# A change to a kernel

A Trainium2 kernel in raw Bass. Each change is traced through the code before it is run; then its result is given, and at the end why.

## The inputs

From the reference program:

~~~python
kernel_name = 'mk_flamingo_gated_d1_seqx_r4_c8bf11'
~~~

The reference program's inputs, by name, type and shape:

~~~text
x: float32 [4, 512, 512]
itok_BxS_13_99985: int32 [4, 512]
ctx_2048: float32 [4, 512, 512]
g_xattn: float32 [1]
g_ffn: float32 [1]
L0_ffn_ln1_w: float32 [512]
L0_ffn_ln2_w: float32 [512]
L0_ffn_Wq: float32 [512, 512]
L0_ffn_Wk: float32 [512, 512]
L0_ffn_Wv: float32 [512, 512]
L0_ffn_Wo: float32 [512, 512]
L0_ffn_A: float32 [512, 16]
L0_ffn_B: float32 [16, 2048]
L0_ffn_W_in_base: float32 [2048, 512]
L0_ffn_W_up_base: float32 [2048, 512]
L0_ffn_W_down: float32 [512, 2048]
~~~

## The kernel

This version passes the check below. Parts that the changes do not touch are left out, as marked.

~~~python
from contextlib import ExitStack
import concourse.bass as bass
from concourse import mybir
F32 = mybir.dt.float32
F32R = mybir.dt.float32r
I32 = mybir.dt.int32
ALU = mybir.AluOpType
ACT = mybir.ActivationFunctionType
AXX = mybir.AxisListType.X
P = 128
NB, S, D = 4, 512, 512
T = NB * S
DT = D // P
TT = S // P
NT = T // P
E = 4
PER_EXPERT = 25000 // E
ITEMS = T // P + E - 1
EW = DT * D
H, HD, R = 16, 32, 16
QH = P // HD
NQ = H // QH
F = 2048
NCH = F // P
CW = 2 * DT * P
LN_EPS, RMS_EPS = 1e-5, 1e-6
MASKED = -1e30
SCALE = float(HD) ** -0.5
MOD_SCALE = 0.1
HI, LO = 0, 1
Q_LO, Q_HI, K_HI, K_LO = range(4)
GATE, UP, YS, QKB, ATT = (0, 6), (3, 7), (1, 2, 4, 5), 3, 7
SCORE = {3: (0, 0, 0), 2: (1, 0, 512), 0: (1, 384, 896), 1: (2, 0, 1024)}
ROWS = (0, 3, 6, 7)
FIRST_ROWS = (0, 1, 2, 3)
FIRST_QK = (6, 3)
VALUES, LOW_RANK = (6, 4), 5
TURNED = {0: (4, 0, 0), 1: (5, 0, 512), 3: (5, 384, 896), 2: (6, 0, 1024)}
PACKED = 1280
NORM_DVE, NORM_ACT, NORM_POOL = 3, 0, (1, 2)
TURN_ORDER = (2, 1, 3, 0)
TURNED_BANKS = ((6, 256, 1024), (5, 512, 512), (4, 512, 0))
COPY_AT = {(0, 0): (1, 1), (0, 2): (2, 0), (1, 0): (2, 1), (1, 2): (3, 0), (2, 0): (3, 1)}
WEIGHTS_AT = {(0, 0): (2, 1), (0, 2): (3, 0), (1, 0): (3, 1)}
PART_OF = {2: 1, 1: 2, 3: 2, 0: 3}
RING = (12, 13, 14, 15, 0, 1, 2, 3)
NS = len(RING)
GROUPS = ((0,), (1, 2), (3, 4), (5, 6), (7, 8, 9), (10, 11, 12, 13), (14, 15, 16, 17, 18))
GROUP_OF = {i: g for g, items in enumerate(GROUPS) for i in items}
IC = 20
FIRST_ITEMS = TT + E - 1
OC_PARTS = 4
K_LN = 2 * TT + (13 + 12) + TT
NORM_AT = 4
UP_PARTS = 6
UP_FROM = H - 1 - UP_PARTS
PARTS = ((HI, HI), (LO, HI), (HI, LO))
def build(nc, x, ids, wexp, wov, amat, bmat, ln, gates, wqk, wmlp, out):
    ctx = ExitStack()
    with ctx:
        def sb(name, shape, dt=F32):
            return ctx.enter_context(nc.sbuf_tensor(name, shape, dt))
        def sem(name):
            return ctx.enter_context(nc.semaphore(name))
        res = nc.dram_tensor("residual", [T, D], F32).ap()
        ys = nc.dram_tensor("y_rows", [T + P, D], F32).ap()
# ... lines 67 to 74 left out
        vp = flat[:, 6656:6656 + TT * H * R].rearrange("p (t h r) -> p t h r", t=TT, h=H)
# ... lines 76 to 79 left out
        def carve(start, n):
            return wrf[:, start:start + n]
# ... lines 82 to 84 left out
        VS = QH * 2 * R
# ... lines 86 to 91 left out
        hT = sb("hT", [P, 2, DT, S], F32R)
# ... lines 93 to 98 left out
        apad = sb("apad", [P, DT, P], F32R)
# ... lines 100 to 168 left out
        haT, att_low, att_sum, zrow = xi[0:R, :], ysb[0:R, :], act_sb[0:R, :], sil[0:R, :]
        bank = [ctx.enter_context(nc.psum_tensor(f"bank{k}", [P, 512], F32)) for k in range(8)]
# ... lines 171 to 187 left out
        y_done, y_copied, y_stored = sem("y_done"), sem("y_copied"), sem("y_stored")
# ... lines 189 to 191 left out
        vp_done, vpa_ok, vpb_ok = sem("vp_done"), sem("vpa_ok"), sem("vpb_ok")
        ha_done, ha_low, ha_ok = sem("ha_done"), sem("ha_low"), sem("ha_ok")
        wq_hi, wq_lo = sem("wq_hi"), sem("wq_lo")
        qk_done, qk_hi, qk_lo = sem("qk_done"), sem("qk_hi"), sem("qk_lo")
        stk = [sem(f"stk{k}") for k in range(2)]
        vst_hi, vst_lo = sem("vst_hi"), sem("vst_lo")
        s_done, nb_ok, exp_ok = sem("s_done"), sem("nb_ok"), sem("exp_ok")
# ... lines 199 to 203 left out
        cg_hi, cg_lo, cd_hi, cd_lo = (sem(n) for n in ("cg_hi", "cg_lo", "cd_hi", "cd_lo"))
# ... lines 205 to 208 left out
        def prob_rows(par, qt):
            at = SCORE[qt][2]
            return prob[par][:, at:at + P * (qt + 1)]
        def gu_view(cols):
            return cols.rearrange("p (m d f) -> p m d f", m=2, d=DT)
        def loads_of(b, c):
            half = c // 2
            return b * (16 * NCH // 2) + half * 16 + 16
        def ring(i):
            return big[:, RING[i % NS], :]
        def landings(i):
            return 16 * (i // NS + 1)
        def expert_raw(e):
            return stream[:, e, :] if e < 2 else wstage[:, e - 2, :]
# ... lines 223 to 229 left out
            def load_expert(e):
                sp.dma_start(expert_raw(e), wexp[:, e, :]).then_inc(exp_in[e], 16)
# ... lines 232 to 249 left out
            def load_y(b):
                rows = y_tiles[bass.ds(b, 1)]
                sp.wait_ge(hb_turned, b * TT)
                sp.dma_start(hb, rows).then_inc(y_in, 16)
            def load_chunk(b, c, par, first=False):
                if not first:
                    sp.wait_ge(cg_lo, b * NCH + c - 1)
                sp.dma_start(stream[:, par, 0:CW], wmlp[:, bass.ds(c, 1), 0:CW]).then_inc(cg_in[par], 16)
                if not first:
                    sp.wait_ge(cd_lo, b * NCH + c - 1)
                sp.dma_start(stream[:, par, CW:CW + D], wmlp[:, bass.ds(c, 1), CW:CW + D]).then_inc(cd_in[par], 16)
# ... lines 261 to 274 left out
            def load_x(b):
                rows = x_tiles[bass.ds(b, 1)]
                sp.wait_ge(p_turned, b * (H * 3))
                sp.dma_start(x1, rows).then_inc(x1_in, 16)
            def store_residual(b):
                rows = res_tiles[bass.ds(b, 1)]
                sp.wait_ge(ln_own, (b + 1) * K_LN)
                sp.dma_start(rows, x1).then_inc(res_out, 16)
            def load_residual(b, first=False):
                rows = res_tiles[bass.ds(b, 1)]
                if not first:
                    sp.wait_ge(out_in, b * 16)
                sp.dma_start(xt, rows).then_inc(res_in, 16)
            def load_next(b):
                for par in range(2):
                    cols = wmlp[:, par:par + 1, :]
                    sp.wait_ge(cg_lo, b * NCH + NCH - 1 + par)
                    sp.dma_start(stream[:, par, 0:CW], cols[:, :, 0:CW]).then_inc(cg_in[par], 16)
                    sp.wait_ge(cd_lo, b * NCH + NCH - 1 + par)
                    sp.dma_start(stream[:, par, CW:CW + D], cols[:, :, CW:CW + D]).then_inc(cd_in[par], 16)
            def store_before(b):
                rows = out_tiles[bass.ds(b - 1, 1)]
                sp.wait_ge(fin_out, b + 1)
                sp.dma_start(rows, xt).then_inc(out_in, 16)
            def batch(b, more, first=False):
                for j in range(2):
                    load_stack(b, 0, j)
                if not first:
                    store_before(b)
                for j in range(2, QH):
                    load_stack(b, 0, j)
                if not first:
                    load_residual(b)
                for q in range(1, NQ):
                    for j in range(QH):
                        load_stack(b, q, j)
                if more:
                    load_y(b + 1)
                    load_x(b + 1)
                with sp.Fori(1, NCH // 2) as c2:
                    for par in range(2):
                        load_chunk(b, c2 * 2 + par, par)
                if more:
                    store_residual(b + 1)
                if more:
                    load_next(b)
                else:
                    for tt in range(TT):
                        sp.wait_ge(fin_out, b + 2 + tt)
                        sp.dma_start(out_tiles[b, :, tt, :], xt[:, tt, :]).then_inc(out_in, 16)
# ... lines 325 to 366 left out
            def weights_high(b, q, which):
                pool.wait_ge(qk_done, (b * NQ + q - 1) * 2 + which + 1)
                g.tensor_copy(wqs[:, HI, which, :, :], wqk_v[:, which, :, q * P:q * P + P]).then_inc(wq_hi, 1)
            def weights_low(b, q, which):
                pool.wait_ge(wq_hi, (b * NQ + q) * 2 + which + 1)
                g.tensor_tensor(wqs[:, LO, which, :, :], wqk_v[:, which, :, q * P:q * P + P],
                                wqs[:, HI, which, :, :].bitcast(F32), ALU.subtract).then_inc(wq_lo, 1)
            def gather(i):
                if i >= NS:
                    pool.wait_ge(xn_ok, i - NS + 1)
                elif RING[i] < 8:
                    pool.wait_ge(woa_ok, DT)
                g.indirect_dma_start(ring(i), None, x[0:T, :],
                                     bass.IndirectOffsetOnAxis(ap=gidx[:, i:i + 1], axis=0)).then_inc(row_in[i % NS], 16)
            def scatter(i):
                pool.wait_ge(y_copied, i + 1)
                g.indirect_dma_start(ys, bass.IndirectOffsetOnAxis(ap=sidx[:, i:i + 1], axis=0),
                                     ysb[:, :], None).then_inc(y_stored, 16)
            def turn(i):
                for k in range(NS + 2 if i else NS, NS + 3):
                    if i + k < ITEMS:
                        gather(i + k)
                scatter(i)
# ... lines 390 to 420 left out
            def normalise(n):
                pool.wait_ge(rr_ok, n + 1)
                for qt in NORM_POOL:
                    rows = prob_rows(n % 2, qt)
                    g.tensor_scalar(rows, rows, rr[:, n % 2, qt:qt + 1], None, ALU.mult).then_inc(pn_pool, 1)
# ... lines 426 to 442 left out
        def _(pe):
# ... lines 444 to 457 left out
            def out_products(ct):
                for dt in range(DT):
                    mm = pe.matmul(bank[1][:, ct * R:ct * R + R],
                                   wo_raw[:, dt * D + ct * P:dt * D + ct * P + P], araw[:, dt, :],
                                   start=dt == 0, stop=dt == DT - 1)
                mm.then_inc(woa_ok, 1)
            def value_products(dt):
                for ct in range(DT):
                    mm = pe.matmul(bank[2 + dt // 2][:, 256 * (dt % 2) + 64 * ct:256 * (dt % 2) + 64 * ct + 64],
                                   wv_raw[:, ct * D + dt * P:ct * D + dt * P + P],
                                   bd[:, ct, :, :].rearrange("p h r -> p (h r)"), start=True, stop=True)
                mm.then_inc(vw_mm, 1)
# ... lines 470 to 485 left out
            XB, HB, AB, YB = 4, 5, 6, 7
            wflat = wr
            def turn_x(i, first=False):
                pe.wait_ge(xn_ok, i + 1)
                if not first:
                    pe.wait_ge(xt_lo, i)
                for k in range(DT):
                    mm = pe.transpose(bank[XB][:, k * P:k * P + P], xi[:, k * P:k * P + P], ident[:, :])
                mm.then_inc(x_turned, 1)
            def first_product(w, i, first=False):
                pe.wait_ge(xt_lo, i + 1)
                if not first:
                    pe.wait_ge(h_gated, i)
                split_product(bank[HB][:, :], lambda p, k: xTs[:, p, k * P:k * P + P],
                              lambda p, k: wflat[:, p, bass.ds(w + k * D, D)], DT).then_inc(h_done, 1)
            def turn_act(i, first=False):
                pe.wait_ge(h_gated, i + 1)
                if not first:
                    pe.wait_ge(at_lo, i)
                for k in range(DT):
                    mm = pe.transpose(bank[AB][:, k * P:k * P + P], act_sb[:, k * P:k * P + P], ident[:, :])
                mm.then_inc(a_turned, 1)
            def second_product(w, i, first=False):
                pe.wait_ge(at_lo, i + 1)
                if not first:
                    pe.wait_ge(y_copied, i)
                split_product(bank[YB][:, :], lambda p, k: aTs[:, p, k * P:k * P + P],
                              lambda p, k: wflat[:, p, bass.ds(w + k * D, D)], DT).then_inc(y_done, 1)
            def weight_of(i):
                return pe.value_load(itab[0:1, bass.ds(i, 1)], min_val=0, max_val=(E - 1) * EW)
            def own_expert(e):
                pe.wait_ge(exp_hi, e + 1)
                pe.wait_ge(exp_lo, e + 1)
                return e * EW
# ... lines 520 to 538 left out
            turn_act(E)
            def turn_rows(b, tiles, to=ROWS):
                pe.wait_ge(hb_ok, b * TT + TT)
                for dt in tiles:
                    for tt in range(TT):
                        mm = pe.transpose(bank[to[dt]][:, tt * P:tt * P + P], hb[:, tt, dt * P:dt * P + P],
                                          ident[:, :])
                    mm.then_inc(hb_turned, 1)
            def item_step(i):
                first_product(weight_of(i), i)
                turn_x(i + 1)
                second_product(weight_of(i - 1), i - 1)
                turn_act(i)
# ... lines 552 to 561 left out
            second_product(weight_of(last - 1), last - 1)
            turn_act(last)
            second_product(weight_of(last), last)
            pe.wait_ge(apad_ok, 1)
            pe.wait_ge(const_ok, 5)
            def project(b, q, which, to=QKB, half=None):
                n = b * NQ + q
                if half != 1:
                    pe.wait_ge(wq_lo, n * 2 + which + 1)
                    if q:
                        pe.wait_ge(qk_lo, n * 2 + which)
                tiles = DT if half is None else DT // 2
                at = tiles if half == 1 else 0
                mm = split_product(bank[to][:, :], lambda p, k: wqs[:, p, which, at + k, :],
                                   lambda p, k: hT[:, p, at + k, :], tiles,
                                   start=half != 1, stop=half != 0, skip=half is not None)
                if half != 0:
                    mm.then_inc(qk_done, 1)
            def score_rows(par, qt, start):
                bk, col, _ = SCORE[qt]
                w = P * (qt + 1)
                pe.matmul(bank[bk][:, col:col + w], stack[:, par, 0, qt * P:qt * P + P],
                          stack[:, par, 1, 0:w], start=start, stop=False, skip_group_check=True)
            def mask(bk, at, n):
                pe.matmul(bank[bk][:, at:at + P * n], identr[:, :], maskr[:, 0:P * n],
                          start=False, stop=True, skip_group_check=True).then_inc(s_done, 1)
            def scores_last(n, par, loads, first=False):
                pe.wait_ge(stk[par], loads)
                if not first:
                    pe.wait_ge(exp_ok, n * 4 - 3)
                score_rows(par, 3, True)
                mask(0, 3 * P, 1)
            def scores_middle(n, par, first=False):
                if not first:
                    pe.wait_ge(exp_ok, n * 4 - 1)
                score_rows(par, 2, True)
                score_rows(par, 0, False)
                mask(1, 2 * P, 2)
            def scores_second(n, par, first=False):
                if not first:
                    pe.wait_ge(exp_ok, n * 4)
                score_rows(par, 1, True)
                mask(2, P, 1)
            def scores(n, par, loads, first=False):
                scores_last(n, par, loads, first)
                scores_middle(n, par, first)
                scores_second(n, par, first)
            def turn(n, par, kt, qt):
                bk, col, _ = TURNED[kt]
                src = SCORE[qt][2] + kt * P
                mm = pe.transpose(bank[bk][:, col + (qt - kt) * P:col + (qt - kt) * P + P],
                                  prob[par][:, src:src + P], ident[:, :])
                if qt == TT - 1 and kt != 1:
                    mm.then_inc(p_turned, 1)
            def turn_tiles(n, par, kt, first=False):
                if not first and kt != 3:
                    pe.wait_ge(pt_lo, (n - 1) * 3 + PART_OF[kt])
                for qt in range(kt, TT):
                    turn(n, par, kt, qt)
            def wait_probs(n):
                pe.wait_ge(pn_ok, n + 1)
                pe.wait_ge(pn_act, n + 1)
                pe.wait_ge(pn_pool, (n + 1) * len(NORM_POOL))
            def stack_loads(b, head):
                return (b * (H // 2) + head // 2) * 48 + 48
            def project_part(b, head):
                q, j = head // QH, head % QH
                if q < NQ - 2:
                    project(b, q + 2, j // 2, half=j % 2)
            def head_step(b, q, j):
                n = (b * NQ + q) * QH + j
                head, other = q * QH + j, (j + 1) % 2
                def attend(kt, part):
                    _, _, at = TURNED[kt]
                    at_row = 64 * (j // 2) + R * (j % 2)
                    return pe.matmul(bank[ATT][0:3 * R, kt * P:S], vst[:, q % 2, kt, at_row:at_row + 3 * R],
                                     pts[:, j % 2, part, at:at + S - kt * P], start=head == 0 and kt == 0 and part == HI, stop=False,
                                     skip_group_check=True)
                if j == 0:
                    pe.wait_ge(vst_lo, b * NQ + q + 1)
                if head < H - 1:
                    wait_probs(n + 1)
                    for kt in TURN_ORDER:
                        turn_tiles(n + 1, other, kt)
                if head < H - 3:
                    pe.wait_ge(exp_ok, (n + 3) * 4 - 1)
                    score_rows(other, 2, True)
                    score_rows(other, 0, False)
                if head < H - 1:
                    first, second, third, last = (0, 1, 3, 2) if head == 0 else TURN_ORDER
                    attend(first, HI)
                    if head < H - 3:
                        mask(1, 2 * P, 2)
                        pe.wait_ge(exp_ok, (n + 3) * 4)
                        score_rows(other, 1, True)
                        mask(2, P, 1)
                    attend(first, LO)
                    for kt in (second, third):
                        attend(kt, HI)
                        attend(kt, LO)
                    attend(last, HI)
                    project_part(b, head + 1)
                    if head >= UP_FROM:
                        if head == UP_FROM:
                            pe.wait_ge(qk_lo, (b + 1) * (NQ * 2))
                            pe.wait_ge(cg_hi, b * NCH + 1)
                            pe.wait_ge(cg_lo, b * NCH + 1)
                        up_part(0, head - UP_FROM)
                    if head < H - 4:
                        scores_last(n + 4, j % 2, stack_loads(b, head + 4))
                    attend(last, LO).then_inc(pv_done, 1)
                else:
                    for kt in TURN_ORDER:
                        if kt != 3:
                            pe.wait_ge(pt_lo, n * 3 + PART_OF[kt])
                        attend(kt, HI)
                        mm = attend(kt, LO)
                    mm.then_inc(pv_done, 1)
            def gate_product(par):
                split_product(bank[GATE[par]][:, :], lambda p, k: wch[:, par, p, k * P:k * P + P],
                              lambda p, k: hT[:, p, k, :], DT, stop=False)
            def modulate(par):
                pe.matmul(bank[GATE[par]][:, :], bchunk[:, par, :], zst[:, :], start=False,
                          stop=True).then_inc(g_done, 1)
            def up_product(par):
                split_product(bank[UP[par]][:, :], lambda p, k: wch[:, par, p, (DT + k) * P:(DT + k) * P + P],
                              lambda p, k: hT[:, p, k, :], DT).then_inc(u_done, 1)
            def up_part(par, part):
                n = DT * len(PARTS) // UP_PARTS
                for i in range(part * n, part * n + n):
                    k, (pl, pr) = i // len(PARTS), PARTS[i % len(PARTS)]
                    mm = pe.matmul(bank[UP[par]][:, :], wch[:, par, pl, (DT + k) * P:(DT + k) * P + P],
                                   hT[:, pr, k, :], start=i == 0, stop=i == DT * len(PARTS) - 1,
                                   skip_group_check=True)
                if part == UP_PARTS - 1:
                    mm.then_inc(u_done, 1)
            def gate_up(b, c, par):
                n = b * NCH + c
                pe.wait_ge(cg_hi, n + 1)
                pe.wait_ge(cg_lo, n + 1)
                pe.wait_ge(gu_ok, n - 1)
                gate_product(par)
                modulate(par)
                up_product(par)
            def down(b, c, par, by_tile=False, first=False):
                n = b * NCH + c
                pe.wait_ge(gu_lo, n + 1)
                pe.wait_ge(cd_lo, n + 1)
                for tt in range(TT):
                    mm = split_product(bank[YS[tt]][:, :], lambda p, k: actr[:, par, p, tt * P:tt * P + P],
                                       lambda p, k: wch[:, par, p, CW:CW + D], 1, start=first, stop=False, skip=True)
                    if by_tile or tt == TT - 1:
                        mm.then_inc(d_done, 1)
            def values(tiles):
                for tt in tiles:
                    mm = split_product(bank[VALUES[tt // 2]][:, 256 * (tt % 2):256 * (tt % 2) + 256],
                                       lambda p, k: hT[:, p, k, tt * P:tt * P + P],
                                       lambda p, k: vw[:, p, k, :], DT)
                mm.then_inc(vp_done, 1)
            def batch(b, more):
                pe.wait_ge(ht_lo, b * 4 + 4)
                project(b, 0, 0, FIRST_QK[0])
                pe.wait_ge(y_copied, ITEMS)
                project(b, 0, 1, FIRST_QK[1])
                pe.wait_ge(fin_out, b + 1)
                for k in range(DT):
                    for part in (HI, LO):
                        mm = pe.matmul(bank[LOW_RANK][:, :], apad[:, k, :], hT[:, part, k, :],
                                       start=k == 0 and part == HI, stop=k == DT - 1 and part == LO)
                mm.then_inc(ha_done, 1)
                pe.wait_ge(qk_lo, b * (NQ * 2) + 1)
                values((0, 1))
                pe.wait_ge(qk_lo, b * (NQ * 2) + 2)
                scores(b * H, 0, stack_loads(b, 0), first=True)
                project(b, 1, 0)
                scores(b * H + 1, 1, stack_loads(b, 1))
                values((2, 3))
                project(b, 1, 1)
                wait_probs(b * H)
                pe.wait_ge(vpa_ok, b + 1)
                turn_tiles(b * H, 0, 2, first=True)
                pe.wait_ge(ha_ok, b + 1)
                turn_tiles(b * H, 0, 1, first=True)
                turn_tiles(b * H, 0, 3, first=True)
                pe.wait_ge(vpb_ok, b + 1)
                turn_tiles(b * H, 0, 0, first=True)
                scores(b * H + 2, 0, stack_loads(b, 2))
                project_part(b, 0)
                scores_last(b * H + 3, 1, stack_loads(b, 3))
                for q in range(NQ):
                    for j in range(QH):
                        head_step(b, q, j)
                pe.wait_ge(exp_ok, (b + 1) * H * 4)
                gate_product(0)
                pe.wait_ge(cg_hi, b * NCH + 2)
                pe.wait_ge(cg_lo, b * NCH + 2)
                pe.wait_ge(at_sum, b + 1)
                up_product(1)
                pe.wait_ge(zs_ok, b + 1)
                modulate(0)
                gate_product(1)
                modulate(1)
                down(b, 0, 0, first=True)
                with pe.Fori(1, NCH // 2 - 1) as c2:
                    gate_up(b, c2 * 2, 0)
                    down(b, c2 * 2 - 1, 1)
                    gate_up(b, c2 * 2 + 1, 1)
                    down(b, c2 * 2, 0)
                gate_up(b, NCH - 2, 0)
                down(b, NCH - 3, 1)
                gate_up(b, NCH - 1, 1)
                if more:
                    pe.wait_ge(gu_ok, b * NCH + NCH - 1)
                    turn_rows(b + 1, (0, 1))
                down(b, NCH - 2, 0)
                if more:
                    pe.wait_ge(gu_ok, (b + 1) * NCH)
                    turn_rows(b + 1, (2, 3))
                down(b, NCH - 1, 1, by_tile=not more)
# ... lines 781 to 783 left out
        def _(act):
            a = nc.scalar
            def copy(dst, src):
                return a.activation(dst, src, ACT.Copy)
            def expert_high(e):
                act.wait_ge(exp_in[e], 16)
                copy(wr[:, HI, e * EW:(e + 1) * EW], expert_raw(e)).then_inc(exp_hi, 1)
            act.wait_ge(zeros_ok, 1)
            zeros = zeror[0:96, :].bitcast(F32)
# ... lines 793 to 809 left out
            def normalise_rows(i):
                act.wait_ge(norm_ok, GROUP_OF[i] + 1)
                if i:
                    act.wait_ge(x_turned, i)
                a.activation(xi[:, :], ring(i), ACT.Identity, bias=lmb[:, i:i + 1],
                             scale=lma[:, i:i + 1]).then_inc(xn_ok, 1)
            def x_high(i):
                act.wait_ge(x_turned, i + 1)
                if i:
                    act.wait_ge(h_done, i)
                copy(xTs[:, HI, :], bank[4][:, :]).then_inc(xt_hi, 1)
            def silu(i):
                act.wait_ge(h_done, i + 1)
                if i:
                    act.wait_ge(h_gated, i)
                a.activation(sil[:, :], bank[5][:, :], ACT.Silu).then_inc(h_silu, 1)
            def act_high(i):
                act.wait_ge(a_turned, i + 1)
                if i:
                    act.wait_ge(y_done, i)
                copy(aTs[:, HI, :], bank[6][:, :]).then_inc(at_hi, 1)
            def copy_y(i):
                act.wait_ge(y_done, i + 1)
                if i:
                    act.wait_ge(y_stored, i * 16)
                copy(ysb[:, :], bank[7][:, :]).then_inc(y_copied, 1)
            def values_high():
                act.wait_ge(vw_mm, DT)
                for dt in range(DT):
                    a.activation(vw[:, HI, dt, :], bank[2 + dt // 2][:, 256 * (dt % 2):256 * (dt % 2) + 256],
                                 ACT.Copy, scale=lns[:, 0, dt:dt + 1]).then_inc(vw_hi, 1)
            def split_wqk(b, q):
                for which in range(2):
                    copy(wqs[:, HI, which, :, :], wqk_v[:, which, :, q * P:q * P + P]).then_inc(wq_hi, 1)
            def split_qk(b, q, which, at=QKB):
                n = b * NQ + q
                act.wait_ge(qk_done, n * 2 + which + 1)
                if which == 0 and q >= 2:
                    for k in range(2):
                        act.wait_ge(stk[k], (n - 1) * 96)
                copy(qk[:, q % 2, (Q_HI, K_HI)[which], :], bank[at][:, :]).then_inc(qk_hi, 1)
            def exponentials(n, par):
                for qt, maxima in ((3, 1), (2, 3), (0, 3), (1, 4)):
                    act.wait_ge(nb_ok, n * 4 + maxima)
                    bk, col, at = SCORE[qt]
                    w = P * (qt + 1)
                    a.activation(prob[par][:, at:at + w], bank[bk][:, col:col + w], ACT.Exp,
                                 bias=nb[:, qt:qt + 1], accum_out=rs[:, par, qt:qt + 1]).then_inc(exp_ok, 1)
            def normalise(n, par):
                act.wait_ge(rr_ok, n + 1)
                rows = prob_rows(par, NORM_ACT)
                a.activation(rows, rows, ACT.Copy, scale=rr[:, par, NORM_ACT:NORM_ACT + 1]).then_inc(pn_act, 1)
            def values_high_of(b, q):
                if q < 2:
                    act.wait_ge(vpa_ok, b + 1)
                    act.wait_ge(vpb_ok, b + 1)
                else:
                    act.wait_ge(pv_done, (b * NQ + q - 1) * QH)
                copy(vst_v[:, q % 2, :, :, HI, :], vp_v[:, :, 2 * q:2 * q + 2, :]).then_inc(vst_hi, 1)
            def head_step(b, q, j):
                n = (b * NQ + q) * QH + j
                if q < NQ - 1 or j < QH - 1:
                    exponentials(n + 1, (j + 1) % 2)
                if (q, j) in COPY_AT:
                    split_qk(b, *COPY_AT[q, j])
                if q == 0 and j == 0:
                    values_high_of(b, 0)
                elif j == 2 and q < NQ - 1:
                    values_high_of(b, q + 1)
                for i, (bk, w, at) in enumerate(TURNED_BANKS):
                    act.wait_ge(p_turned, n * 3 + i + 1)
                    copy(pts[:, j % 2, HI, at:at + w], bank[bk][:, 0:w]).then_inc(pt_hi, 1)
                    if i == 0 and (q < NQ - 1 or j < QH - 1):
                        normalise(n + 1, (j + 1) % 2)
            def split_gate_up(b, c, par):
                act.wait_ge(cg_in[par], loads_of(b, c))
                raw, dst = gu_view(stream[:, par, 0:CW]), gu_view(wch[:, par, HI, 0:CW])
                for dt in range(DT):
                    ins = a.activation(dst[:, :, dt, :], raw[:, :, dt, :], ACT.Copy, scale=lns[:, 1, dt:dt + 1])
                ins.then_inc(cg_hi, 1)
            def down_high(b, c, par):
                act.wait_ge(cd_in[par], loads_of(b, c))
                copy(wch[:, par, HI, CW:CW + D], stream[:, par, CW:CW + D]).then_inc(cd_hi, 1)
            def chunk_step(b, c, par, more=True, first=False):
                n = b * NCH + c
# ... lines 895 to 898 left out
                act.wait_ge(gu_ok, n + 1)
                copy(actr[:, par, HI, :], act_sb[:, :]).then_inc(gu_hi, 1)
                if more:
                    split_gate_up(b, c + 2, par)
            def norm_rows(b, j):
                act.wait_ge(ln_ok, b + 1)
                a.activation(hbf[:, bass.ds(j * D, D)], x1f[:, bass.ds(j * D, D)], ACT.Identity,
                             bias=lnb[:, bass.ds(j, 1)], scale=lna[:, bass.ds(j, 1)]).then_inc(hb_ok, 1)
            def rows_high(b, tiles=range(DT), at=ROWS):
                for dt in tiles:
                    act.wait_ge(hb_turned, b * 4 + dt + 1)
                    copy(hT[:, HI, dt, :], bank[at[dt]][:, :]).then_inc(ht_hi, 1)
            def batch(b, more):
                split_qk(b, 0, 0, FIRST_QK[0])
                split_gate_up(b, 0, 0)
                split_qk(b, 0, 1, FIRST_QK[1])
                split_wqk(b, 1)
                act.wait_ge(ha_done, b + 1)
                act.wait_ge(y_stored, 16 * ITEMS)
                copy(att_low, bank[LOW_RANK][32:32 + R, :]).then_inc(ha_low, 1)
                split_gate_up(b, 1, 1)
                act.wait_ge(const_ok, 5)
                a.activation(warm[:, :], ones[:, 0:1], ACT.Exp).then_inc(act_own, 1)
                act.wait_ge(vp_done, b * 2 + 1)
                copy(vp[:, 0:2, :, :].rearrange("p t h r -> p (t h r)"), bank[VALUES[0]][:, :]).then_inc(vpa_ok, 1)
                act.wait_ge(res_out, (b + 1) * 16)
                exponentials(b * H, 0)
                split_qk(b, 1, 0)
                normalise(b * H, 0)
                for q in range(NQ):
                    for j in range(QH):
                        head_step(b, q, j)
                for par in range(2):
                    down_high(b, par, par)
                act.wait_ge(pv_done, (b + 1) * H)
                copy(att_low, bank[ATT][32:32 + R, :]).then_inc(at_low, 1)
                act.wait_ge(at_sum, b + 1)
                a.activation(att_low, att_sum, ACT.Tanh).then_inc(mod_ok, 1)
                act.wait_ge(z_ok, b + 1)
                act.wait_ge(zst_zero, 1)
                copy(zst[0:R, :], zrow)
                copy(zst[64:64 + R, :], zrow).then_inc(zs_hi, 1)
                for par in range(2):
                    chunk_step(b, par, par, first=True)
                if more:
                    with act.Fori(1, NORM_AT) as c2:
                        for par in range(2):
                            chunk_step(b, c2 * 2 + par, par)
                    with act.Fori(NORM_AT, NORM_AT + 2) as c2:
                        for par in range(2):
                            chunk_step(b, c2 * 2 + par, par)
                            norm_rows(b + 1, c2 * 2 + par - 2 * NORM_AT)
                    with act.Fori(NORM_AT + 2, NCH // 2 - 1) as c2:
                        for par in range(2):
                            chunk_step(b, c2 * 2 + par, par)
                    split_wqk(b + 1, 0)
                else:
                    with act.Fori(1, NCH // 2 - 1) as c2:
                        for par in range(2):
                            chunk_step(b, c2 * 2 + par, par)
                chunk_step(b, NCH - 2, 0, more=False)
                chunk_step(b, NCH - 1, 1, more=False)
                if more:
                    rows_high(b + 1)
            def low_rank_high(row):
                act.wait_ge(bst_zero, 1)
                act.wait_ge(b_in, 16)
                copy(bst[row:row + R, :], braw).then_inc(bst_hi, 1)
            normalise_rows(0)
            x_high(0)
# ... lines 969 to 1006 left out
        def _(dve):
            v = nc.vector
            own = [0]
            def step(ins):
                own[0] += 1
                return ins.then_inc(dve_own, 1)
            def settle():
                dve.wait_ge(dve_own, own[0])
            def link(ins):
                step(ins)
                settle()
# ... lines 1018 to 1094 left out
            def slot(k, width=8, start=0):
                return nr[:, 8 * k + start:8 * k + start + width]
            def aggregate(n, mark, done):
                done()
                mark(v.memset(slot(CARRIER), 0.0))
                for j in range(n):
                    mark(v.bn_aggr(mv[:, j, :], st[:, 6 * j:6 * j + 6]))
                done()
            def root_guess(mark, done):
                mark(v.tensor_scalar(nri[:, :], slot(ARG).bitcast(I32), 1, None, ALU.arith_shift_right))
                done()
                mark(v.tensor_scalar(slot(ROOT).bitcast(I32), nri[:, :], -1.0, float(0x5F3759DF), ALU.mult, ALU.add))
                done()
# ... lines 1108 to 1117 left out
            def expert_low(e):
                dve.wait_ge(exp_hi, e + 1)
                v.tensor_tensor(wr[:, LO, e * EW:(e + 1) * EW], expert_raw(e),
                                wr[:, HI, e * EW:(e + 1) * EW].bitcast(F32), ALU.subtract).then_inc(exp_lo, 1)
            def item_stats(i):
                k = i - GROUPS[GROUP_OF[i]][0]
                dve.wait_ge(row_in[i % NS], landings(i))
                step(v.bn_stats(sti[:, 6 * k:6 * k + 6], ring(i)))
# ... lines 1126 to 1146 left out
            def x_low(i):
                dve.wait_ge(xt_hi, i + 1)
                v.tensor_tensor(xTs[:, LO, :], bank[4][:, :], xTs[:, HI, :].bitcast(F32),
                                ALU.subtract).then_inc(xt_lo, 1)
            def gated(i):
                dve.wait_ge(h_silu, i + 1)
                v.tensor_tensor(act_sb[:, :], bank[5][:, :], sil[:, :], ALU.mult).then_inc(h_gated, 1)
            def act_low(i):
                dve.wait_ge(at_hi, i + 1)
                v.tensor_tensor(aTs[:, LO, :], bank[6][:, :], aTs[:, HI, :].bitcast(F32),
                                ALU.subtract).then_inc(at_lo, 1)
            def low_rank_low(half):
                cols = slice(F // 2 * half, F // 2 * (half + 1))
                dve.wait_ge(bst_hi, 2)
                v.tensor_tensor(bst[64:64 + R, cols], braw[:, cols], bst[0:R, cols].bitcast(F32),
                                ALU.subtract).then_inc(bst_ok, 1)
# ... lines 1163 to 1169 left out
            def low(dst, src, high, done):
                v.tensor_tensor(dst, src, high.bitcast(F32), ALU.subtract).then_inc(done, 1)
            def qk_low(b, q, which, at=QKB):
                dve.wait_ge(qk_hi, (b * NQ + q) * 2 + which + 1)
                low(qk[:, q % 2, (Q_LO, K_LO)[which], :], bank[at][:, :], qk[:, q % 2, (Q_HI, K_HI)[which], :], qk_lo)
            def maxima(n):
                for i, qts in enumerate(((3,), (2, 0), (1,))):
                    dve.wait_ge(s_done, n * 3 + i + 1)
                    for qt in qts:
                        bk, col, _ = SCORE[qt]
                        v.reduce_max(nb[:, qt:qt + 1], bank[bk][:, col:col + P * (qt + 1)], AXX,
                                     negate=True).then_inc(nb_ok, 1)
            def normalise(n, par):
                dve.wait_ge(exp_ok, n * 4 + 4)
                v.reciprocal(rr[:, par, :], rs[:, par, :]).then_inc(rr_ok, 1)
                dve.wait_ge(rr_ok, n + 1)
                rows = prob_rows(par, NORM_DVE)
                v.tensor_scalar(rows, rows, rr[:, par, NORM_DVE:NORM_DVE + 1], None, ALU.mult).then_inc(pn_ok, 1)
            def values_low_of(b, q):
                dve.wait_ge(vst_hi, b * NQ + q + 1)
                low(vst_v[:, q % 2, :, :, LO, :], vp_v[:, :, 2 * q:2 * q + 2, :], vst_v[:, q % 2, :, :, HI, :], vst_lo)
            def head_step(b, q, j):
                one_more, two_more = q < NQ - 1 or j < QH - 1, q < NQ - 1 or j < QH - 2
                n = (b * NQ + q) * QH + j
                if one_more:
                    normalise(n + 1, (j + 1) % 2)
                if (q, j) in COPY_AT:
                    qk_low(b, *COPY_AT[q, j])
                if two_more:
                    maxima(n + 2)
                for i, (bk, w, at) in enumerate(TURNED_BANKS):
                    dve.wait_ge(pt_hi, n * 3 + i + 1)
                    low(pts[:, j % 2, LO, at:at + w], bank[bk][:, 0:w], pts[:, j % 2, HI, at:at + w], pt_lo)
                if q == 0 and j == 0:
                    values_low_of(b, 0)
                elif j == 2 and q < NQ - 1:
                    values_low_of(b, q + 1)
            def gate_up_low(b, c, par):
                dve.wait_ge(cg_hi, b * NCH + c + 1)
                raw, high, dst = (gu_view(t) for t in (stream[:, par, 0:CW], wch[:, par, HI, 0:CW], wch[:, par, LO, 0:CW]))
                for dt in range(DT):
                    ins = v.scalar_tensor_tensor(out=dst[:, :, dt, :], in0=raw[:, :, dt, :], scalar=lns[:, 1, dt:dt + 1],
                                                 in1=high[:, :, dt, :].bitcast(F32), op0=ALU.mult, op1=ALU.subtract)
                v.tensor_copy(bchunk[:, par, :], bst[:, bass.ds(c * P, P)].bitcast(F32)).then_inc(cg_lo, 1)
            def down_low(b, c, par):
                dve.wait_ge(cd_hi, b * NCH + c + 1)
                low(wch[:, par, LO, CW:CW + D], stream[:, par, CW:CW + D], wch[:, par, HI, CW:CW + D], cd_lo)
# ... lines 1217 to 1228 left out
            def x1_tile(b, j):
# ... lines 1230 to 1233 left out
                v.scalar_tensor_tensor(out=rows, in0=hbf[:, bass.ds(j * D, D)], scalar=tg[:, 0:1], in1=rows,
                                       op0=ALU.mult, op1=ALU.add).then_inc(ln_own, 1)
                dve.wait_ge(ln_own, b * K_LN + j * 2 + 1)
                v.bn_stats(st[:, bass.ds(j * 6, 6)], rows).then_inc(ln_own, 1)
            def norm_factors(b, half):
                mine = [2 * TT if half == 0 else 2 * TT + 13]
                def mark(ins):
                    mine[0] += 1
                    ins.then_inc(ln_own, 1)
                def done():
                    dve.wait_ge(ln_own, b * K_LN + mine[0])
# ... lines 1245 to 1269 left out
            def residual(b, j):
                rows = x1f[:, bass.ds(j * D, D)]
                factor, term = nr[:, bass.ds(j + 8 * SM, 1)], nr[:, bass.ds(j + 8 * T2, 1)]
                dve.wait_ge(hb_ok, b * TT + j + 1)
                v.tensor_scalar(rows, rows, factor, term, ALU.mult, ALU.add).then_inc(ln_own, 1)
            def rows_low(b, tiles=range(DT), at=ROWS):
                for dt in tiles:
                    dve.wait_ge(ht_hi, b * 4 + dt + 1)
                    low(hT[:, LO, dt, :], bank[at[dt]][:, :], hT[:, HI, dt, :], ht_lo)
            def batch(b, more):
                for which in range(2):
                    qk_low(b, 0, which, FIRST_QK[which])
                gate_up_low(b, 0, 0)
                dve.wait_ge(ha_low, b + 1)
                v.tensor_tensor(haT, bank[LOW_RANK][0:R, :], att_low, ALU.add).then_inc(ha_ok, 1)
                maxima(b * H)
                gate_up_low(b, 1, 1)
                normalise(b * H, 0)
                qk_low(b, 1, 0)
                maxima(b * H + 1)
                dve.wait_ge(vp_done, b * 2 + 2)
                v.tensor_copy(vp[:, 2:4, :, :].rearrange("p t h r -> p (t h r)"),
                              bank[VALUES[1]][:, :]).then_inc(vpb_ok, 1)
                for q in range(NQ):
                    for j in range(QH):
                        head_step(b, q, j)
                for par in range(2):
                    down_low(b, par, par)
                dve.wait_ge(at_low, b + 1)
                v.tensor_tensor(att_sum, bank[ATT][0:R, :], att_low, ALU.add).then_inc(at_sum, 1)
                dve.wait_ge(mod_ok, b + 1)
                v.scalar_tensor_tensor(out=zrow, in0=att_low, scalar=MOD_SCALE, in1=haT,
                                       op0=ALU.mult, op1=ALU.mult).then_inc(z_ok, 1)
                dve.wait_ge(zs_hi, b + 1)
                low(zst[32:32 + R, :], zrow, zst[0:R, :], zs_ok)
                for par in range(2):
                    chunk_step(b, par, par, first=True)
                if more:
# ... lines 1308 to 1399 left out
                    residual(0, 2 * (i - 15) + 1)
                elif i == ITEMS - 2:
                    rows_low(0, (0, 1), FIRST_ROWS)
            rows_low(0, (2, 3), FIRST_ROWS)
            last = ITEMS - 1
            gated(last)
            act_low(last)
            dve.wait_ge(y_done, ITEMS)
            v.memset(slot(CARRIER), 0.0).then_inc(fin_out, 1)
            with dve.Fori(0, NB - 1) as b:
                batch(b, True)
            batch(NB - 1, False)
def kernel(x, itok_BxS_13_99985, ctx_2048, g_xattn, g_ffn, L0_ffn_ln1_w, L0_ffn_ln2_w, L0_ffn_Wq, L0_ffn_Wk,
           L0_ffn_Wv, L0_ffn_Wo, L0_ffn_A, L0_ffn_B, L0_ffn_W_in_base, L0_ffn_W_up_base, L0_ffn_W_down):
    import concourse.bacc as bacc
    import numpy as np
    from concourse.bass_utils import run_bass_kernel_spmd
    def c(a):
        return np.ascontiguousarray(a)
    def by_row(w):
        w = np.asarray(w)
        return w.reshape(-1, P, w.shape[-1]).transpose(1, 0, 2).reshape(P, -1)
    ctx_2048 = np.asarray(ctx_2048)
    wi, wu = (np.asarray(w).reshape(NCH, P, DT, P).transpose(3, 0, 2, 1).reshape(P, NCH, DT * P)
              for w in (L0_ffn_W_in_base, L0_ffn_W_up_base))
    wd = np.asarray(L0_ffn_W_down).T.reshape(NCH, P, D).transpose(1, 0, 2)
    arrays = {
        "x": c(np.asarray(x).reshape(T, D)),
        "ids": c(np.asarray(itok_BxS_13_99985).reshape(NT, P).T),
        "wexp": c(np.stack([by_row(ctx_2048[e].T) for e in range(E)], 1)),
        "wov": c(np.stack([by_row(L0_ffn_Wo), by_row(L0_ffn_Wv)], 1)),
        "amat": c(by_row(L0_ffn_A).reshape(P, DT, R)),
        "bmat": c(np.asarray(L0_ffn_B)),
        "ln": c(np.stack([np.asarray(w).reshape(DT, P).T for w in (L0_ffn_ln1_w, L0_ffn_ln2_w)], 1)),
        "gates": c(np.stack([np.asarray(g_xattn), np.asarray(g_ffn)], 1)),
        "wqk": c(np.stack([by_row(np.asarray(w).T) for w in (L0_ffn_Wq, L0_ffn_Wk)], 1)),
        "wmlp": c(np.concatenate([wi, wu, wd], 2)),
    }
    nc = bacc.Bacc("TRN2", target_bir_lowering=False, num_devices=1)
    args = {n: nc.dram_tensor(f"in_{n}", a.shape, mybir.dt.from_np(a.dtype), kind="ExternalInput").ap()
            for n, a in arrays.items()}
    out = nc.dram_tensor("out", [T, D], F32, kind="ExternalOutput").ap()
    build(nc, **args, out=out)
    got = run_bass_kernel_spmd(nc, [{f"in_{n}": a for n, a in arrays.items()}], core_ids=[0]).results[0]["out"]
    return got.reshape(NB, S, D)
~~~

## The check

Each version is built for the chip and then run in the instruction-level simulator with its race detector on. The run must end, and the outputs must be finite and agree with the reference within bounds. A version can fail by a data race, a semaphore race, a deadlock, NaN or inf, wrong values, a read of memory that it has not written, or a refusal by the build. The simulator fills memory that was never written with NaN and refuses most reads of bytes that still belong to an earlier tile.

## Change 1, to the kernel above

~~~diff
--- before.py
+++ after.py
@@ -34,13 +34,13 @@
 ROWS = (0, 3, 6, 7)
 FIRST_ROWS = (0, 1, 2, 3)
 FIRST_QK = (6, 3)
-VALUES, LOW_RANK = (6, 4), 5
+VALUES, SECOND_K, LOW_RANK = (6, 7), 5, 2
 TURNED = {0: (4, 0, 0), 1: (5, 0, 512), 3: (5, 384, 896), 2: (6, 0, 1024)}
 PACKED = 1280
 NORM_DVE, NORM_ACT, NORM_POOL = 3, 0, (1, 2)
 TURN_ORDER = (2, 1, 3, 0)
 TURNED_BANKS = ((6, 256, 1024), (5, 512, 512), (4, 512, 0))
-COPY_AT = {(0, 0): (1, 1), (0, 2): (2, 0), (1, 0): (2, 1), (1, 2): (3, 0), (2, 0): (3, 1)}
+COPY_AT = {(0, 2): (2, 0), (1, 0): (2, 1), (1, 2): (3, 0), (2, 0): (3, 1)}
 WEIGHTS_AT = {(0, 0): (2, 1), (0, 2): (3, 0), (1, 0): (3, 1)}
 PART_OF = {2: 1, 1: 2, 3: 2, 0: 3}
 RING = (12, 13, 14, 15, 0, 1, 2, 3)
@@ -52,8 +52,8 @@
 OC_PARTS = 4
 K_LN = 2 * TT + (13 + 12) + TT
 NORM_AT = 4
-UP_PARTS = 6
-UP_FROM = H - 1 - UP_PARTS
+UP_PARTS, UP_FROM = 4, 9
+LOW_RANK_FROM = H - 3
 PARTS = ((HI, HI), (LO, HI), (HI, LO))
 def build(nc, x, ids, wexp, wov, amat, bmat, ln, gates, wqk, wmlp, out):
     ctx = ExitStack()
@@ -568,7 +568,7 @@
                 n = b * NQ + q
                 if half != 1:
                     pe.wait_ge(wq_lo, n * 2 + which + 1)
-                    if q:
+                    if q and to == QKB:
                         pe.wait_ge(qk_lo, n * 2 + which)
                 tiles = DT if half is None else DT // 2
                 at = tiles if half == 1 else 0
@@ -628,6 +628,26 @@
                 q, j = head // QH, head % QH
                 if q < NQ - 2:
                     project(b, q + 2, j // 2, half=j % 2)
+            def low_rank_part(b, half):
+                if half == 0:
+                    pe.wait_ge(nb_ok, (b + 1) * H * 4)
+                for k in (2 * half, 2 * half + 1):
+                    for part in (HI, LO):
+                        mm = pe.matmul(bank[LOW_RANK][:, :], apad[:, k, :], hT[:, part, k, :],
+                                       start=k == 0 and part == HI, stop=k == DT - 1 and part == LO,
+                                       skip_group_check=True)
+                if half == 1:
+                    mm.then_inc(ha_done, 1)
+            def filling(b, head):
+                project_part(b, head + 1)
+                if head == UP_FROM:
+                    pe.wait_ge(qk_lo, (b + 1) * (NQ * 2))
+                    pe.wait_ge(cg_hi, b * NCH + 1)
+                    pe.wait_ge(cg_lo, b * NCH + 1)
+                if UP_FROM <= head < UP_FROM + UP_PARTS:
+                    up_part(0, head - UP_FROM)
+                elif head >= LOW_RANK_FROM:
+                    low_rank_part(b, head - LOW_RANK_FROM)
             def head_step(b, q, j):
                 n = (b * NQ + q) * QH + j
                 head, other = q * QH + j, (j + 1) % 2
@@ -660,13 +680,7 @@
                         attend(kt, HI)
                         attend(kt, LO)
                     attend(last, HI)
-                    project_part(b, head + 1)
-                    if head >= UP_FROM:
-                        if head == UP_FROM:
-                            pe.wait_ge(qk_lo, (b + 1) * (NQ * 2))
-                            pe.wait_ge(cg_hi, b * NCH + 1)
-                            pe.wait_ge(cg_lo, b * NCH + 1)
-                        up_part(0, head - UP_FROM)
+                    filling(b, head)
                     if head < H - 4:
                         scores_last(n + 4, j % 2, stack_loads(b, head + 4))
                     attend(last, LO).then_inc(pv_done, 1)
@@ -724,28 +738,21 @@
                 pe.wait_ge(y_copied, ITEMS)
                 project(b, 0, 1, FIRST_QK[1])
                 pe.wait_ge(fin_out, b + 1)
-                for k in range(DT):
-                    for part in (HI, LO):
-                        mm = pe.matmul(bank[LOW_RANK][:, :], apad[:, k, :], hT[:, part, k, :],
-                                       start=k == 0 and part == HI, stop=k == DT - 1 and part == LO)
-                mm.then_inc(ha_done, 1)
                 pe.wait_ge(qk_lo, b * (NQ * 2) + 1)
                 values((0, 1))
-                pe.wait_ge(qk_lo, b * (NQ * 2) + 2)
+                project(b, 1, 0)
                 scores(b * H, 0, stack_loads(b, 0), first=True)
-                project(b, 1, 0)
+                project(b, 1, 1, SECOND_K)
                 scores(b * H + 1, 1, stack_loads(b, 1))
                 values((2, 3))
-                project(b, 1, 1)
+                scores(b * H + 2, 0, stack_loads(b, 2))
                 wait_probs(b * H)
                 pe.wait_ge(vpa_ok, b + 1)
                 turn_tiles(b * H, 0, 2, first=True)
-                pe.wait_ge(ha_ok, b + 1)
+                pe.wait_ge(qk_lo, b * (NQ * 2) + 4)
                 turn_tiles(b * H, 0, 1, first=True)
                 turn_tiles(b * H, 0, 3, first=True)
-                pe.wait_ge(vpb_ok, b + 1)
                 turn_tiles(b * H, 0, 0, first=True)
-                scores(b * H + 2, 0, stack_loads(b, 2))
                 project_part(b, 0)
                 scores_last(b * H + 3, 1, stack_loads(b, 3))
                 for q in range(NQ):
@@ -872,7 +879,7 @@
                     exponentials(n + 1, (j + 1) % 2)
                 if (q, j) in COPY_AT:
                     split_qk(b, *COPY_AT[q, j])
-                if q == 0 and j == 0:
+                if q == 0 and j == 1:
                     values_high_of(b, 0)
                 elif j == 2 and q < NQ - 1:
                     values_high_of(b, q + 1)
@@ -913,9 +920,6 @@
                 split_gate_up(b, 0, 0)
                 split_qk(b, 0, 1, FIRST_QK[1])
                 split_wqk(b, 1)
-                act.wait_ge(ha_done, b + 1)
-                act.wait_ge(y_stored, 16 * ITEMS)
-                copy(att_low, bank[LOW_RANK][32:32 + R, :]).then_inc(ha_low, 1)
                 split_gate_up(b, 1, 1)
                 act.wait_ge(const_ok, 5)
                 a.activation(warm[:, :], ones[:, 0:1], ACT.Exp).then_inc(act_own, 1)
@@ -925,12 +929,17 @@
                 exponentials(b * H, 0)
                 split_qk(b, 1, 0)
                 normalise(b * H, 0)
+                split_qk(b, 1, 1, SECOND_K)
                 for q in range(NQ):
                     for j in range(QH):
                         head_step(b, q, j)
                 for par in range(2):
                     down_high(b, par, par)
+                act.wait_ge(ha_done, b + 1)
+                act.wait_ge(y_stored, 16 * ITEMS)
+                copy(att_low, bank[LOW_RANK][32:32 + R, :]).then_inc(ha_low, 1)
                 act.wait_ge(pv_done, (b + 1) * H)
+                act.wait_ge(ha_ok, b + 1)
                 copy(att_low, bank[ATT][32:32 + R, :]).then_inc(at_low, 1)
                 act.wait_ge(at_sum, b + 1)
                 a.activation(att_low, att_sum, ACT.Tanh).then_inc(mod_ok, 1)
@@ -1197,6 +1206,10 @@
                     qk_low(b, *COPY_AT[q, j])
                 if two_more:
                     maxima(n + 2)
+                if q == 0 and j == 0:
+                    dve.wait_ge(vp_done, b * 2 + 2)
+                    v.tensor_copy(vp[:, 2:4, :, :].rearrange("p t h r -> p (t h r)"),
+                                  bank[VALUES[1]][:, :]).then_inc(vpb_ok, 1)
                 for i, (bk, w, at) in enumerate(TURNED_BANKS):
                     dve.wait_ge(pt_hi, n * 3 + i + 1)
                     low(pts[:, j % 2, LO, at:at + w], bank[bk][:, 0:w], pts[:, j % 2, HI, at:at + w], pt_lo)
@@ -1280,21 +1293,19 @@
                 for which in range(2):
                     qk_low(b, 0, which, FIRST_QK[which])
                 gate_up_low(b, 0, 0)
-                dve.wait_ge(ha_low, b + 1)
-                v.tensor_tensor(haT, bank[LOW_RANK][0:R, :], att_low, ALU.add).then_inc(ha_ok, 1)
                 maxima(b * H)
                 gate_up_low(b, 1, 1)
                 normalise(b * H, 0)
                 qk_low(b, 1, 0)
                 maxima(b * H + 1)
-                dve.wait_ge(vp_done, b * 2 + 2)
-                v.tensor_copy(vp[:, 2:4, :, :].rearrange("p t h r -> p (t h r)"),
-                              bank[VALUES[1]][:, :]).then_inc(vpb_ok, 1)
+                qk_low(b, 1, 1, SECOND_K)
                 for q in range(NQ):
                     for j in range(QH):
                         head_step(b, q, j)
                 for par in range(2):
                     down_low(b, par, par)
+                dve.wait_ge(ha_low, b + 1)
+                v.tensor_tensor(haT, bank[LOW_RANK][0:R, :], att_low, ALU.add).then_inc(ha_ok, 1)
                 dve.wait_ge(at_low, b + 1)
                 v.tensor_tensor(att_sum, bank[ATT][0:R, :], att_low, ALU.add).then_inc(at_sum, 1)
                 dve.wait_ge(mod_ok, b + 1)
@@ -1406,9 +1417,8 @@
             act_low(last)
             dve.wait_ge(y_done, ITEMS)
             v.memset(slot(CARRIER), 0.0).then_inc(fin_out, 1)
-            with dve.Fori(0, NB - 1) as b:
-                batch(b, True)
-            batch(NB - 1, False)
+            for b in range(NB):
+                batch(b, b < NB - 1)
 def kernel(x, itok_BxS_13_99985, ctx_2048, g_xattn, g_ffn, L0_ffn_ln1_w, L0_ffn_ln2_w, L0_ffn_Wq, L0_ffn_Wk,
            L0_ffn_Wv, L0_ffn_Wo, L0_ffn_A, L0_ffn_B, L0_ffn_W_in_base, L0_ffn_W_up_base, L0_ffn_W_down):
     import concourse.bacc as bacc
~~~

### Trace

1. The hunks, in order.
 - Constants: `VALUES` becomes (6, 7), `SECOND_K` = 5, `LOW_RANK` = 2; `COPY_AT` loses (0,0):(1,1); `UP_PARTS, UP_FROM = 4, 9`; `LOW_RANK_FROM` = 13.
 - `project`: the `qk_lo` wait applies only if `to == QKB`.
 - PE: new `low_rank_part` and `filling`; the low-rank product moves from the batch start to heads 13 and 14; q=1 projections are reordered, K going to bank 5; the scores of head 2 move earlier; waits on `ha_ok` and `vpb_ok` go, and a wait `qk_lo` >= 8b+4 arrives.
 - ACT: `values_high_of(b, 0)` moves to j == 1; the `att_low` copy moves after the heads; `split_qk(b, 1, 1, SECOND_K)` precedes the heads; a wait on `ha_ok` is added.
 - DVE: the bank 7 values copy moves into head 0; `haT` moves after the heads; `qk_low(b,1,1,SECOND_K)` precedes the heads; the `Fori` over b is unrolled.

2. Batch start on PE, b=0. `project(b,0,0,6)` and `project(b,0,1,3)` fill banks 6 and 3. `values((0, 1))` writes bank 6 after `qk_lo` >= 1, so DVE has read Q there. `project(b,1,0)` uses bank 3: `to` is `QKB`, the wait is `qk_lo` >= n*2 = 2, so K of bank 3 has been read; this replaces the removed wait of 2. Both waits are met without anything from later PE work: `qk_low` 0 and 1 stand first on DVE, `split_qk` first on ACT.

3. `wq_lo` for `project(b,1,0)` needs 3 and for K needs 4. ACT's `split_wqk(b, 1)` gives the high part after `split_qk(b,0,1)`. The low part's place is omitted or on Pool (`weights_low`); it depends on `wq_hi`. The scores of head 0 need `stk[0]`, whose loads read `qk` after `qk_lo`. Neither depends on a moved block.

4. Order of scores against banks. Head 0 scores use banks 0, 1, 2. Formerly the first low-rank product was in bank 5. Bank 2 now holds scores at batch start and low rank only at head 13 onward. In the previous batch's tail `YS` uses banks 1, 2, 4, 5; the wait `fin_out >= b+1` was kept, before `values`. It stands before writes to banks 0, 1, 2, 4, 5, 7 here, as in the old order. Bank 7 is `ROWS[3]` and `UP[1]`: its rows are read by ACT and DVE into `hT`, and `ht_lo` >= 4b+4 closes them; `UP[1]` was consumed before `gu_ok`, on which `turn_rows` waited for bank 7. At b=0, bank 7 is `YB`, closed by `y_copied` >= ITEMS.

5. `project(b,1,1,SECOND_K)` writes bank 5 with no `qk_lo` wait. Its prior occupants: `HB`, then `YS[3]` of the preceding batch. `fin_out` covers `YS`. For b=0, `HB` was read by `gated(last)`, on DVE before the `fin_out` memset; ordering follows through `act_low(last)` and `y_done`. Bank 5 is later turned into by `turn_tiles(...,1)`, after `qk_lo` >= 8b+4. DVE's `qk_low(b,1,1,SECOND_K)` raises exactly that count: two for q=0, two for q=1. ACT has read it earlier, since `qk_low` waits `qk_hi`. That closes bank 5.

6. `qk_done` counts: PE order is (0,0),(0,1),(1,0),(1,1), and ACT waits 1..4 in the same order. `COPY_AT` then begins at (2,0), with `qk_lo` >= 4 asked by `project(2,0)`. `project_part(b,0)` runs q=2 half 0 into bank 3 after `qk_lo` >= 4: met before heads on DVE. `wq_lo` for q=2 needs 5; Pool's `weights_high(b,q,...)` waits `qk_done` of the preceding q, i.e. 3, an earlier increment than before. Is there a WAR on `wqs` for `which`=1? `qk_done` 4 is required. Bank 3 also: `project(1,0)`'s read ends at `qk_lo` 3.

7. Could the pre-head part deadlock? PE: scores 0, project K, then scores 1: `exp_ok` >= 1, `stk[1]`; `values((2,3))` into bank 7; then `scores(b*H+2, 0)`: `exp_ok` >= n*4-3 = 5, n*4-1 = 7, n*4 = 8 for n=2. These are the exponentials of head 1. ACT performs `exponentials(n+1)` for head 1 as the first action of `head_step(0,0)`, needing `nb_ok` from `maxima(1)`, which DVE does before the heads. ACT before that: `split_qk(b,1,0)`, `normalise(0)` needing `rr_ok` 1, then `split_qk(1,1)` needing `qk_done` 4, issued by PE before scores 1. DVE: `normalise(0)`, `qk_low(1,0)`, `maxima(1)`, `qk_low(1,1)`. No cycle. Also `rs`/`prob` par 1 have no conflict, head 1 being their first use.

8. After scores 2, PE waits `wait_probs(0)` and `vpa_ok`, turns into bank 6, then waits `qk_lo` 4 and turns into banks 5 and 4. `vpa_ok` covers bank 6: ACT copied `VALUES[0]` before `exponentials(b*H,0)`. Bank 4 formerly held `VALUES[1]`, so dropping `vpb_ok` there is consistent: bank 4 now has only `YS[2]`. But bank 7 is `ATT`: `attend` at head 0 with start=True overwrites bank 7. What orders it after DVE's copy of `VALUES[1]`? Head 0 first waits `vst_lo` >= 1. `values_low_of(b,0)` needs `vst_hi`, raised by ACT's `values_high_of(b,0)`, which waits `vpb_ok`. That closes bank 7.

9. Does that wait cycle? ACT now does `values_high_of(b,0)` in head_step (0,1), after the `exponentials` of head 2 (n+1=2). DVE does `values_low_of(b,0)` at the end of head step (0,0), after `pt_lo` of head 0. ACT's head step (0,0) must not need PE's head 0: its loop waits `p_turned` 1..3, raised by `turn_tiles` before heads, and `normalise(1)` by DVE. Then (0,1): `exponentials(2)` needs `nb_ok` from `maxima(2)` in DVE head 0, whose scores PE already issued. `values_high_of` waits `vpb_ok`, set in DVE head 0 before `pt_hi` waits. DVE then gets `vst_hi`. PE, meanwhile, runs `project_part(b,0)` and `scores_last(3,1)` needing `exp_ok` >= 9: `exponentials(2)` gives its first at ACT (0,1). ACT reaches it without PE. Closed.

10. PE head 0 then: `vst_lo`, `wait_probs(1)`, `turn_tiles(1, ...)` with `pt_lo` 1..3, all from DVE head 0. `pts`, `prob` par unaffected. The next `scores` of head 3 in head step: `exp_ok` >= 11. Fine. Score of head 2 overwriting nothing still read: bank waits used above are exponentials.

11. Stacks: scores 2 need `stack_loads(b,2)` = 96 on stk[0], par 0. Whether SP `load_stack` for j=2 waits on something later is omitted; when not `first`, its loads follow `store_before(b)`, waiting `fin_out` >= b+1, met. If it waits on the reading of stack 0, the `exp_ok`/`s_done` involved are already passed by then.

12. Up parts and low rank. `UP_PARTS`=4: n = 4*3//4 = 3 matmuls each, heads 9–12, 12 in all; stop at i=11. `UP[0]` is bank 3. At head 9 PE waits `qk_lo` >= 8(b+1). Projections: `project_part(b, head+1)` runs up to head 7 argument (q<2), issued at head 6, q=3 K. `COPY_AT` (2,0):(3,1) is head 8 on ACT and DVE. So 8 arrives in DVE head step 8. At PE head 9 before this, has PE supplied all that DVE step 8 needs? DVE head 8: `normalise(9)` needs `exp_ok` 40; scores 9 were issued early; `qk_low(3,1)`; `maxima(10)`, with `scores_last(10)` at head 6 and rest at head 7; `pt_hi` for 8. All issued before. Closed. `project_part(b,15)` has q=3, no action.

13. Low rank at heads 13, 14: bank 2 is `SCORE[1]`. PE waits `nb_ok` >= 64(b+1), but `nb_ok` signals DVE's maxima only; ACT's Exp reads the bank also. Which read is last? `SCORE[1]`=(2,0,512) is read by ACT in `exponentials`, qt=1, last in order, after `nb_ok`=n*4+4. For head 15, n*4+4 = 64(b+1): the wait is met exactly when ACT may begin reading bank 2. But does another wait cover it? At head 13, `wait_probs(n+1)` is head 14: `pn_ok` 15, so `exp_ok` only to head 14. `exp_ok` for head 15 is required by `wait_probs(15)` at head 14, after `low_rank_part` half 0 at head 13.

14. So is a neighbour column an escape? `SCORE[2]` also has (1,0,512) and qt=0 (1,384): bank 1. Bank 2 has only qt=1, columns 0..255. Low rank writes columns 0..511 of bank 2, start=True. The constant must be re-read: `SCORE = {3: (0, 0, 0), 2: (1, 0, 512), 0: (1, 384, 896), 1: (2, 0, 1024)}`; key 1 maps to bank 2, as stated, at prob offset 1024. ACT `exponentials(15)` runs in ACT head step 14, reading `bank[2][:, 0:256]`.

15. Is there an order by other waits in PE head 13? `vst_lo` none (j=1). `turn_tiles(14, ...)` waits `pt_lo` for head 13, that is DVE head step 13, following ACT's copies in step 13; ACT step 14 comes later. `head < H-3` is false at 13, `mask` not run. `attend` has no wait. Nothing requires `exp_ok` 64. DVE's `maxima(15)` is in DVE step 13 (n+2), before `pt_hi` waits of 13, so `nb_ok` 64 is satisfied before PE proceeds, while ACT still has the p_turned copies of 13 and then four Exps of step 14. The matmul overwrites the scores of head 15 that ACT has yet to read.

16. Rest, briefly. The `att_low` chain: `ha_low`, `ha_ok`, then `at_low` after `ha_ok`, so the reuse is ordered; `haT` is ready before `z_ok`. `apad` product done at head 14 gives `ha_done`. `gate_product(0)` uses bank 0 after `exp_ok` 64. `down` writes bank 2 after modulation, hence after `haT`.

17. Weighing: every placement but one closes. The low-rank matmuls at head 13 write bank 2 gated only by `nb_ok`, whereas ACT's last Exp still reads that bank; the Trainium skill's PSUM page says TensorE writing and ScalarE reading one bank and quadrant must be kept apart. The access is unordered on every batch, so the race detector should report it first, ahead of the wrong values it would cause.

Verdict before the run: it fails with a data race (chance of passing: 5 in 100).

### Result

The version failed with a data race.

~~~text
PsumBankConflict: PSUM bank conflict (core 0): PE WRITE(bank2) and the earlier Activation READ(bank2) both use PSUM bank 2, partitions 0-31, and nothing orders them: the earlier instruction is Activation instruction #268 and engine PE is only synchronized with Activation instructions through #264.
Prior Instruction I-7123 : ACT Activation wait:S[nb_ok]>=R[Activation_tmp_7120] out=[dt.float32@big_set+6400:[[8192, 128], [1, 256]], dt.float32@rs_set+5:[[8, 128], [1, 1]]] in=[dt.float32@bank2_set:[[512, 128], [1, 256]], dt.float32@nb_set+1:[[4, 128], [1, 1]], 1, 0] func=ActivationFunctionType.Exp  update:S[exp_ok]++1
Current Instruction I-2790 :  PE Matmult wait:S[nb_ok]>=64 out=[dt.float32@bank2_set:[[512, 128], [1, 512]]] in=[dt.float32r@hT_set:[[4096, 128], [1, 512]], dt.float32r@apad_set:[[512, 128], [1, 128]]] start_tensor_calc=True stop_tensor_calc=False tile_size=(128, 128) tile_position=(0, 0) 
~~~

## Trying a fix

Step 13 found it. The PE write is `low_rank_part`'s first matmul in batch 0 (`nb_ok` >= 64). Activation #268 is head 15's qt=1 Exp (`rs` offset 5: par 1). PE reaches only #264; `exp_ok` >= 64 supplies the missing order.

~~~diff
--- before.py
+++ after.py
@@ -631,5 +631,5 @@
             def low_rank_part(b, half):
                 if half == 0:
-                    pe.wait_ge(nb_ok, (b + 1) * H * 4)
+                    pe.wait_ge(exp_ok, (b + 1) * H * 4)
                 for k in (2 * half, 2 * half + 1):
                     for part in (HI, LO):
~~~

Each head raises `exp_ok` four times, so 64(b+1) includes head 15's last Exp, which itself follows the maxima through `nb_ok`. Deadlock is the new risk: that Exp needs ACT step 13, whose turns PE issued at head 12, and DVE's `maxima(15)`, whose scores PE finished there. No later PE work is needed. A hidden second fault in a moved block or in left-out lines remains possible. Chance of passing: 85 in 100.

The patched version passed the check.

The run confirms that `exp_ok` at 64(b+1) orders the low-rank write behind head 15's Exps and that no deadlock follows in the simulator; the patched version was not run on a chip. This cures the fault. PE now waits at head 13 until the Exps of ACT step 14 finish, so half 0 cannot overlap them. Running both halves at head 14, after `wait_probs(15)`, would also put them behind those Exps.

## Why change 1 failed

A semaphore that releases both a writer and a reader still to come orders nothing between the two. The message asks for an order between the two engines' uses of one bank. The Trainium skill's PSUM page gives the reason: a TensorE write and a ScalarE read in one bank and quadrant at once raise `PSUM_COLLISION` and mostly give wrong reads. Even without overlap in time, a write that came first would replace the scores. A run on a chip can therefore give wrong values; the version was not run there. Before the change, the product sat at the batch start in bank 5, which holds no scores.

The trace in hindsight. The forecast before the first run was right; steps 13 to 15 decided it.

Step 8 has a false sentence: "bank 4 now has only `YS[2]`". The code also puts `XB` (4) and `TURNED[0]` there; the conclusion about `vpb_ok` does not hang on it. Step 10's "all from DVE head 0" is also too wide: of the three semaphores in `wait_probs(1)`, `pn_act` comes from ACT and `pn_pool` from Pool; nothing in the verdict rests on it. Step 13 writes `SCORE[1]` as (2,0,512); the code has (2, 0, 1024), as step 14 reads it, and the bank and columns are the same. Step 7's "first use" holds only within a batch, since head 15 of the batch before also used `prob[1]`. Step 15's copies of step 13 can be outstanding when `nb_ok` reaches 64, but not when the matmul issues: `turn_tiles(14, ...)` has waited for `pt_lo` of head 13, and only the four Exps, #265 to #268, are left unordered.

Step 4's "`UP[1]` was consumed before `gu_ok`", step 5's "`fin_out` covers `YS`" for later batches, step 11 on `load_stack` and part of step 3 rest on left-out lines. The patched version keeps the printed rearrangement these steps examined and passed, so in the simulator those doubts closed.

To carry over. When a PE product is moved into a PSUM bank, check that its own wait or a chain of earlier waits puts it after the completion of every earlier access by another engine to the same bank and quadrant. A wait on the semaphore that merely lets such an access start is not enough by itself.
